# Address precomputation in the ring-buffer load/store loops, and the wait that guards the rewrite of the scaled weights in a fused GroupNorm, MLP and patch-filter kernel

A Trainium2 kernel in raw Bass, reviewed for correctness before it was run.

## The reference

~~~python
import numpy as np
import jax
import jax.numpy as jnp
def _softmax(x, axis=-1):
    return jax.nn.softmax(x, axis=axis)
def _gelu(x):
    return jax.nn.gelu(x, approximate=True)
def _silu(x):
    return jax.nn.silu(x)
def _sigmoid(x):
    return jax.nn.sigmoid(x)
def _layernorm(x, axis=-1, eps=1e-5):
    m = jnp.mean(x, axis=axis, keepdims=True)
    v = jnp.var(x, axis=axis, keepdims=True)
    return (x - m) / jnp.sqrt(v + eps)
def _scatter_add(tgt, idx, src, axis=0):
    return tgt.at[idx].add(src)
def _segment_sum(src, seg, n):
    return jax.ops.segment_sum(src, seg, n)
kernel_name = 'mk_conv_preact_d1_conv_nchw64_92bac9'
def setup_inputs(seed: int = 0):
    np.random.seed(seed)
    _w = jnp.asarray
    def _rec_inputs():
        import jax
        import jax.numpy as jnp
        _gk = jax.random.key(seed)
        x = -0.000125 + 0.9999 * jax.random.normal(jax.random.fold_in(_gk, 1), (8, 64, 256, 256), jnp.float32)
        return x
    x = _rec_inputs()
    def _L0_conv_setup():
        import jax, jax.numpy as jnp
        import numpy as np
        P = 4
        key = jax.random.key(seed)
        k = jax.random.split(key, 6)
        B, C, H, W, HID = (8, 64, 256, 256, 256)
        return {'x': jax.random.normal(k[0], (B, C, H, W), dtype=jnp.float32), 'w1': jax.random.normal(k[1], (HID, C), dtype=jnp.float32) * 0.05, 'b1': jax.random.normal(k[2], (HID,), dtype=jnp.float32) * 0.05, 'w2': jax.random.normal(k[3], (C, HID), dtype=jnp.float32) * 0.05, 'b2': jax.random.normal(k[4], (C,), dtype=jnp.float32) * 0.05, 'cweight': jax.random.normal(k[5], (P, P // 2 + 1, C, 2), dtype=jnp.float32)}
    _L0_conv_all = _L0_conv_setup()
    _L0_conv_in = {k: v for k, v in _L0_conv_all.items() if k in ('w1', 'b1', 'w2', 'b2', 'cweight', )}
    del _L0_conv_all
    return {
        "x": x,
        "L0_conv_w1": _L0_conv_in["w1"],
        "L0_conv_b1": _L0_conv_in["b1"],
        "L0_conv_w2": _L0_conv_in["w2"],
        "L0_conv_b2": _L0_conv_in["b2"],
        "L0_conv_cweight": _L0_conv_in["cweight"],
    }
def reference(x, L0_conv_w1, L0_conv_b1, L0_conv_w2, L0_conv_b2, L0_conv_cweight):
    import jax
    import jax.numpy as jnp
    def _L0_conv_ref(x, w1, b1, w2, b2, cweight):
        import jax, jax.numpy as jnp
        import numpy as np
        P = 4
        h = jnp.einsum('bchw,oc->bohw', x, w1) + b1[None, :, None, None]
        h = jax.nn.gelu(h, approximate=False)
        y = jnp.einsum('bchw,oc->bohw', h, w2) + b2[None, :, None, None]
        b, c, H, W = y.shape
        y = y.reshape(b, c, H // P, P, W // P, P).transpose(0, 2, 4, 3, 5, 1)
        yf = jnp.fft.rfft2(y.astype(jnp.float32), axes=(3, 4), norm='ortho')
        w = cweight[..., 0] + 1j * cweight[..., 1]
        yf = yf * w
        y = jnp.fft.irfft2(yf, s=(P, P), axes=(3, 4), norm='ortho')
        y = y.transpose(0, 5, 1, 3, 2, 4).reshape(b, c, H, W)
        return y.astype(x.dtype)
    def _gn(v, G=32, eps=1e-5):
        B_, C_, H_, W_ = v.shape
        g = v.reshape(B_, G, C_ // G, H_, W_)
        m = jnp.mean(g, axis=(2, 3, 4), keepdims=True)
        s = jnp.var(g, axis=(2, 3, 4), keepdims=True)
        return ((g - m) / jnp.sqrt(s + eps)).reshape(v.shape)
    def _ln_c(v, eps=1e-6):
        m = jnp.mean(v, axis=1, keepdims=True)
        s = jnp.var(v, axis=1, keepdims=True)
        return (v - m) / jnp.sqrt(s + eps)
    def _ln_t(v, eps=1e-5):
        m = jnp.mean(v, axis=-1, keepdims=True)
        s = jnp.var(v, axis=-1, keepdims=True)
        return (v - m) / jnp.sqrt(s + eps)
    def _to_tokens(v):
        B_, C_, H_, W_ = v.shape
        return v.reshape(B_, C_, H_ * W_).transpose(0, 2, 1)
    def _from_tokens(t, like):
        B_, C_, H_, W_ = like.shape
        return t.transpose(0, 2, 1).reshape(B_, C_, H_, W_)
    x = x + _L0_conv_ref(_gn(x), L0_conv_w1, L0_conv_b1, L0_conv_w2, L0_conv_b2, L0_conv_cweight)
    return x
_drawn_inputs = setup_inputs
def setup_inputs(seed=0):
    import zlib
    import numpy as np
    out = dict(_drawn_inputs(seed))
    spreads = {}
    factors = {}
    for name, (base, spread) in spreads.items():
        noise = np.random.default_rng([zlib.crc32(name.encode()), seed]).standard_normal(out[name].shape)
        drawn = base * np.exp(spread * noise) if base else spread * noise
        out[name] = jnp.asarray(drawn.astype(out[name].dtype))
    for name, factor in factors.items():
        out[name] = (out[name] * factor).astype(out[name].dtype)
    return out
~~~

## The kernel before

This version failed with a data race:

~~~text
RaceCondition: Single-core race (core 0)
WRITE(w1hi) without proper synchronization with prior op READ(w1hi) which is PE instruction #1491, but this WRITE is only synchronized with PE instructions through #1486.
Prior Instruction I-1625 :  PE Matmult out=[dt.float32@hps_set:[[2048, 128], [1, 512]]] in=[dt.float32r@xlo_set+512:[[1024, 64], [1, 512]], dt.float32r@w1hi_set:[[256, 64], [1, 128]]] start_tensor_calc=False stop_tensor_calc=True tile_size=(64, 128) tile_position=(0, 0) 
Current Instruction I-953 : DVE TensorCopy wait:S[chain]>=29 out=[dt.float32r@w1hi_set:[[256, 128], [1, 256]]] in=[dt.float32@w1s_set:[[256, 128], [1, 256]]]  update:S[chain]++1
~~~

~~~python
from contextlib import ExitStack
import numpy as np
import concourse.bass as bass
from concourse import mybir
F32 = mybir.dt.float32
F32R = mybir.dt.float32r
ALU = mybir.AluOpType
ACT = mybir.ActivationFunctionType
B, C, H, W, HID = 8, 64, 256, 256, 256
PATCH = 4
GROUPS = 32
EPS = 1e-5
P = 128
KH = HID // P
NI = 2
ROWS = 2 * PATCH
UW = ROWS // NI * W
CW = UW // 2
UNITS = H // ROWS
PAIRS = UNITS // 2
RING = UNITS + 4
NQ = 2 * (W // PATCH)
STAT = 6
CONSTS = 7
NORM_STEPS = 15
TAPS = 16
def filter_tables():
    table = np.zeros((NI, 24, 2 * TAPS))
    r = np.arange(PATCH)
    for u in range(PATCH):
        for v in range(PATCH // 2 + 1):
            for z in range(2):
                angle = 2 * np.pi * (u * r[:, None] + v * r[None, :]) / PATCH
                taps = (np.cos(angle) if z == 0 else -np.sin(angle)) / PATCH**2
                if v == 1:
                    taps = 2 * taps
                for n in range(TAPS):
                    al, be, t, to = (n >> 3) & 1, (n >> 2) & 1, (n >> 1) & 1, n & 1
                    for i in range(NI):
                        for other in range(2):
                            io = i ^ other
                            d, e = (io - i) & 1, (to - t) & 1
                            sign = (-1) ** (al * (io < i) + be * (to < t))
                            k = sum((-1) ** (al * a + be * s) * taps[d + 2 * a, e + 2 * s]
                                    for a in range(2) for s in range(2))
                            table[i, u * 6 + v * 2 + z, other * TAPS + n] = sign * k / 4
    return np.round(table * 64) / 64
def program(nc, x, w1t, b1t, w2t, b2t, cwt, table, masks, out):
    ctx = ExitStack()
    with ctx:
        def sb(name, shape, dt=F32):
            return ctx.enter_context(nc.sbuf_tensor(name, shape, dt))
        def ps(name, shape):
            return ctx.enter_context(nc.psum_tensor(name, shape, F32))
        def sem(name):
            return ctx.enter_context(nc.semaphore(name))
        ring = sb("ring", [P, RING, UW])
        xhi = sb("xhi", [P, 2, CW], F32R)
        xlo = sb("xlo", [P, 2, CW], F32R)
        hid = sb("hid", [P, 2, KH, NI, CW])
        ycopy = sb("ycopy", [P, 2 * W])
        eo = sb("eo", [P, 2, UW // 2])
        vin = sb("vin", [P, 2, 2, 2, NQ])
        zcopy = sb("zcopy", [P, UW // 2])
        gj = sb("gj", [P, 2, 2, 2, NQ])
        conv = sb("conv", [P, UW])
        taps = sb("taps", [P, TAPS, P])
        w1 = sb("w1", [P, HID])
        w1s = sb("w1s", [P, HID])
        w1hi = sb("w1hi", [P, HID], F32R)
        w1lo = sb("w1lo", [P, HID], F32R)
        w2 = sb("w2", [P, KH, C])
        b1 = sb("b1", [P, KH])
        b2 = sb("b2", [P, 1])
        cw = sb("cw", [24, C])
        tab = sb("tab", [24, NI, 2 * TAPS])
        mask = sb("mask", [P, 2, P])
        diag = sb("diag", [P, 2 * TAPS])
        stats = sb("stats", [P, UNITS, 2 * STAT])
        mv = sb("mv", [P, 2])
        part = sb("part", [P, 1])
        swapped = sb("swapped", [P, 1])
        rows = sb("rows", [P, 1])
        buddy = sb("buddy", [P, 1])
        mean = sb("mean", [P, 1])
        var = sb("var", [P, 1])
        rstd = sb("rstd", [P, 1])
        nhalf = sb("nhalf", [P, 1])
        hps = ps("hps", [P, KH, NI, CW])
        yps = ps("yps", [P, 2, CW])
        zps = ps("zps", [P, 2, 2, 2, NQ])
        consts_in = sem("consts_in")
        x_in = [sem("x_in0"), sem("x_in1")]
        x_out = [sem("x_out0"), sem("x_out1")]
        diag_ready = sem("diag_ready")
        diag_copied = sem("diag_copied")
        taps_made = sem("taps_made")
        staged = sem("staged")
        scaled = sem("scaled")
        mm1_done = sem("mm1_done")
        gelu_done = sem("gelu_done")
        mm2_done = sem("mm2_done")
        ycopied = sem("ycopied")
        y_read = sem("y_read")
        v_ready = sem("v_ready")
        z_ready = sem("z_ready")
        zcopied = sem("zcopied")
        z_read = sem("z_read")
        conv_ready = sem("conv_ready")
        added = sem("added")
        xhi_done = sem("xhi_done")
        chain = sem("chain")
        var_ready = sem("var_ready")
        rstd_ready = sem("rstd_ready")
        stats_done = sem("stats_done")
        x_v = x.rearrange("n c (u r i) w -> n u i c r w", r=ROWS // NI, i=NI)
        out_v = out.rearrange("n c (u r i) w -> n u i c r w", r=ROWS // NI, i=NI)
        block = ctx.enter_context(nc.Block())
        @block.sync
        def _(sp):
            def load(pair, k):
                u = 2 * (pair % PAIRS) + k
                slot = (2 * pair + k) % RING
                for i in range(NI):
                    sp.dma_start(
                        ring[i * C:(i + 1) * C, bass.ds(slot, 1), :].rearrange("c o (r w) -> c (o r) w", w=W),
                        x_v[pair // PAIRS, u, i]).then_inc(x_in[k], 16)
            def store(pair, k):
                u = 2 * (pair % PAIRS) + k
                slot = (2 * pair + k) % RING
                for i in range(NI):
                    sp.dma_start(
                        out_v[pair // PAIRS, u, i],
                        ring[i * C:(i + 1) * C, bass.ds(slot, 1), :].rearrange("c o (r w) -> c (o r) w", w=W),
                    ).then_inc(x_out[k], 16)
            for k in range(2):
                load(0, k)
            for dst, src in ((w1, w1t), (w2, w2t), (b1, b1t), (b2, b2t), (cw, cwt), (tab, table), (mask, masks)):
                sp.dma_start(dst[:], src).then_inc(consts_in, 16)
            with sp.Fori(1, RING // 2) as pair:
                for k in range(2):
                    sp.wait_ge(x_in[k], 32 * pair)
                    load(pair, k)
            with sp.Fori(0, B * PAIRS - RING // 2) as pair:
                for k in range(2):
                    sp.wait_ge(added, 2 * pair + k + 2)
                    store(pair, k)
                    sp.wait_ge(x_out[k], 32 * pair + 32)
                    sp.wait_ge(x_in[k], 32 * pair + 32 * (RING // 2))
                    load(pair + RING // 2, k)
            with sp.Fori(B * PAIRS - RING // 2, B * PAIRS) as pair:
                for k in range(2):
                    sp.wait_ge(added, 2 * pair + k + 2)
                    sp.wait_ge(x_out[k], 32 * pair)
                    store(pair, k)
            for k in range(2):
                sp.wait_ge(x_out[k], 32 * B * PAIRS)
        @block.gpsimd
        def _(pool):
            def rstd_of_image(n):
                pool.wait_ge(var_ready, n + 1)
                nc.gpsimd.tensor_tensor(rstd[:], var[:], nhalf[:], ALU.pow).then_inc(rstd_ready, 1)
            def add_unit(g):
                slot = ring[:, bass.ds(g % RING, 1), :].rearrange("p o (b j w) -> p (o b) j w", b=2, j=2)
                pool.wait_ge(conv_ready, g + 1)
                nc.gpsimd.tensor_tensor(slot, slot, conv[:].rearrange("p (j b w) -> p b j w", j=2, b=2),
                                        ALU.add).then_inc(added, 1)
            pool.sem_inc(added, 1)
            rstd_of_image(0)
            with pool.Fori(0, UNITS - 2) as g:
                add_unit(g)
            rstd_of_image(1)
            with pool.Fori(1, B - 1) as n:
                with pool.Fori(0, UNITS) as u:
                    add_unit(UNITS * n + u - 2)
                rstd_of_image(n + 1)
            with pool.Fori(UNITS * (B - 1) - 2, UNITS * B) as g:
                add_unit(g)
        @block.scalar
        def _(act):
            def gelu(c, par):
                for k in range(KH):
                    act.wait_ge(mm1_done, KH * c + k + 1)
                    nc.scalar.activation(hid[:, par, k], hps[:, k], ACT.Gelu,
                                         bias=b1[:, k:k + 1]).then_inc(gelu_done, 1)
            def copy_y(g):
                act.wait_ge(mm2_done, 2 * g + 2)
                nc.scalar.activation(ycopy[:].rearrange("p (b w) -> p b w", b=2), yps[:, :, W:2 * W],
                                     ACT.Identity, bias=b2[:, 0:1]).then_inc(ycopied, 1)
            def copy_z(g):
                act.wait_ge(z_ready, g + 1)
                nc.scalar.copy(zcopy[:], zps[:, 1].rearrange("p a b q -> p (a b q)")).then_inc(zcopied, 1)
            act.wait_ge(consts_in, 16 * CONSTS)
            for c in range(3):
                gelu(c, c % 2)
            copy_y(0)
            with act.Fori(1, UNITS * B - 1) as g:
                gelu(2 * g + 1, 1)
                copy_z(g - 1)
                gelu(2 * g + 2, 0)
                copy_y(g)
            last = UNITS * B - 1
            gelu(2 * last + 1, 1)
            copy_z(last - 1)
            copy_y(last)
            copy_z(last)
        @block.vector
        def _(dve):
            V = nc.vector
            def make_taps():
                dve.wait_ge(consts_in, 16 * CONSTS)
                dve.wait_ge(diag_ready, 1)
                V.tensor_copy(diag[:], zps[:, 0, 0, 0, 0:2 * TAPS]).then_inc(diag_copied, 1)
                dve.wait_ge(diag_copied, 1)
                for n in range(TAPS):
                    same = V.tensor_scalar(taps[:, n], mask[:, 0], diag[:, n:n + 1], None, ALU.mult)
                same.then_inc(taps_made, 1)
                dve.wait_ge(taps_made, 1)
                for n in range(TAPS):
                    other = V.scalar_tensor_tensor(taps[:, n], mask[:, 1], diag[:, TAPS + n:TAPS + n + 1],
                                                   taps[:, n], ALU.mult, ALU.add)
                other.then_inc(taps_made, 1)
            def statistics(pair, v, k):
                dve.wait_ge(x_in[k], 32 * pair + 32)
                for h in range(2):
                    last = V.bn_stats(stats[:, bass.ds(2 * v + k, 1), h * STAT:(h + 1) * STAT],
                                      ring[:, bass.ds((2 * pair + k) % RING, 1), h * CW:(h + 1) * CW])
                return last
            def normalisation(n):
                step = [0]
                def then(ins):
                    step[0] += 1
                    ins.then_inc(chain, 1)
                    dve.wait_ge(chain, NORM_STEPS * n + step[0])
                def group_sum():
                    V.tensor_copy(swapped[0:C], part[C:P])
                    then(V.tensor_copy(swapped[C:P], part[0:C]))
                    then(V.tensor_tensor(rows[:], part[:], swapped[:], ALU.add))
                    then(V.stream_shuffle(buddy[:], rows[:], [m ^ 1 for m in range(32)]))
                    then(V.tensor_tensor(rows[:], rows[:], buddy[:], ALU.add))
                then(V.bn_aggr(mv[:], stats[:].rearrange("p u s -> p (u s)")))
                then(V.tensor_copy(part[:], mv[:, 0:1]))
                group_sum()
                then(V.tensor_scalar(mean[:], rows[:], 0.25, None, ALU.mult))
                then(V.tensor_tensor(part[:], mv[:, 0:1], mean[:], ALU.subtract))
                then(V.scalar_tensor_tensor(part[:], part[:], part[:], mv[:, 1:2], ALU.mult, ALU.add))
                group_sum()
                V.tensor_scalar(var[:], rows[:], 0.25, EPS, ALU.mult, ALU.add).then_inc(var_ready, 1)
                dve.wait_ge(rstd_ready, n + 1)
                then(V.tensor_scalar(w1s[:], w1[:], rstd[:], None, ALU.mult))
                if not isinstance(n, int):
                    dve.wait_ge(mm1_done, 2 * KH * UNITS * n)
                then(V.tensor_copy(w1hi[:], w1s[:]))
                V.tensor_tensor(w1lo[:], w1s[:], w1hi[:].bitcast(F32), ALU.subtract).then_inc(scaled, 1)
                assert step[0] == NORM_STEPS
            def rows_of(g, par):
                return ring[:, bass.ds(g % RING, 1), par * CW:(par + 1) * CW].rearrange("p o f -> p (o f)")
            def stage_hi(g, par, first=False):
                if not first:
                    dve.wait_ge(mm1_done, KH * (2 * g + par - 1))
                V.tensor_scalar(xhi[:, par], rows_of(g, par), mean[:], None,
                                ALU.subtract).then_inc(xhi_done, 1)
            def stage_lo(g, par):
                dve.wait_ge(xhi_done, 2 * g + par + 1)
                V.scalar_tensor_tensor(xlo[:, par], rows_of(g, par), mean[:],
                                       xhi[:, par].bitcast(F32),
                                       ALU.subtract, ALU.subtract).then_inc(staged, 1)
            def sums_over_j(g):
                dve.wait_ge(ycopied, g + 1)
                for alpha, op in enumerate((ALU.add, ALU.subtract)):
                    last = V.scalar_tensor_tensor(eo[:, alpha].rearrange("p (b w) -> p b w", b=2), yps[:, :, 0:W],
                                                  b2[:, 0:1], ycopy[:].rearrange("p (b w) -> p b w", b=2),
                                                  ALU.add, op)
                last.then_inc(y_read, 1)
            def sums_over_s(g):
                dve.wait_ge(y_read, g + 1)
                e = eo[:].rearrange("p a (q s t) -> p s a t q", s=2, t=2)
                V.tensor_tensor(vin[:, 0], e[:, 0], e[:, 1], ALU.add)
                V.tensor_tensor(vin[:, 1], e[:, 0], e[:, 1], ALU.subtract).then_inc(v_ready, 1)
            def back_over_alpha(g):
                dve.wait_ge(zcopied, g + 1)
                z1 = zcopy[:].rearrange("p (a b q) -> p a b q", a=2, b=2)
                V.tensor_tensor(gj[:, 0], zps[:, 0], z1, ALU.add)
                V.tensor_tensor(gj[:, 1], zps[:, 0], z1, ALU.subtract).then_inc(z_read, 1)
            def back_over_beta(g):
                dve.wait_ge(z_read, g + 2)
                dve.wait_ge(added, g + 1)
                o = conv[:].rearrange("p (j q s t) -> p s j t q", j=2, s=2, t=2)
                V.tensor_tensor(o[:, 0], gj[:, :, 0], gj[:, :, 1], ALU.add)
                V.tensor_tensor(o[:, 1], gj[:, :, 0], gj[:, :, 1], ALU.subtract).then_inc(conv_ready, 1)
            def unit(g, more=(), stage=True, back=True):
                sums_over_j(g)
                if stage:
                    stage_hi(g + 2, 0)
                sums_over_s(g)
                if stage:
                    stage_lo(g + 2, 0)
                if back:
                    back_over_alpha(g - 1)
                for statistic in more[:1]:
                    statistics(*statistic)
                if back:
                    back_over_beta(g - 1)
                for statistic in more[1:]:
                    last = statistics(*statistic)
                if stage:
                    stage_hi(g + 2, 1)
                    stage_lo(g + 2, 1)
                elif len(more) > 1:
                    return last
            def inner_pair(pair, v, following, first=False):
                for k in range(2):
                    unit(2 * pair + k, more=[(pair + PAIRS, v, k)] if following else [], back=not (first and k == 0))
            def last_pair(pair, n, following):
                g = 2 * pair
                if following:
                    unit(g, more=[(pair + PAIRS, PAIRS - 1, k) for k in range(2)], stage=False).then_inc(stats_done, 1)
                    dve.wait_ge(stats_done, n + 2)
                    normalisation(n + 1)
                    for par in range(2):
                        stage_hi(g + 2, par)
                        stage_lo(g + 2, par)
                    unit(g + 1)
                else:
                    unit(g, stage=False)
                    unit(g + 1, stage=False)
            dve.sem_inc(z_read, 1)
            V.memset(nhalf[:], -0.5)
            make_taps()
            with dve.Fori(0, PAIRS - 1) as pair:
                for k in range(2):
                    statistics(pair, pair, k)
            statistics(PAIRS - 1, PAIRS - 1, 0)
            statistics(PAIRS - 1, PAIRS - 1, 1).then_inc(stats_done, 1)
            dve.wait_ge(stats_done, 1)
            normalisation(0)
            for g in range(2):
                for par in range(2):
                    stage_hi(g, par, first=g == 0)
                    stage_lo(g, par)
            inner_pair(0, 0, True, first=True)
            with dve.Fori(1, PAIRS - 1) as v:
                inner_pair(v, v, True)
            last_pair(PAIRS - 1, 0, True)
            with dve.Fori(1, B - 1) as n:
                with dve.Fori(0, PAIRS - 1) as v:
                    inner_pair(PAIRS * n + v, v, True)
                last_pair(PAIRS * n + PAIRS - 1, n, True)
            with dve.Fori(0, PAIRS - 1) as v:
                inner_pair(PAIRS * (B - 1) + v, v, False)
            last_pair(PAIRS * B - 1, B - 1, False)
            back_over_alpha(UNITS * B - 1)
            back_over_beta(UNITS * B - 1)
        @block.tensor
        def _(pe):
            T = nc.tensor
            def mm1(c, par):
                pe.wait_ge(staged, c + 1)
                for k in range(KH):
                    if not (isinstance(c, int) and c == 0):
                        pe.wait_ge(gelu_done, KH * (c - 1) + k + 1)
                    for n, (a, b) in enumerate(((w1hi, xhi), (w1lo, xhi), (w1hi, xlo))):
                        for i in range(NI):
                            rows = slice(i * C, (i + 1) * C)
                            last = T.matmul(hps[:, k, i], a[rows, k * P:(k + 1) * P], b[rows, par],
                                            start=n == 0, stop=n == 2)
                    last.then_inc(mm1_done, 1)
            def mm2(c, par):
                pe.wait_ge(gelu_done, KH * c + KH)
                for k in range(KH):
                    for i in range(NI):
                        last = T.matmul(yps[i * C:(i + 1) * C, par], w2[:, k], hid[:, par, k, i],
                                        start=k == 0, stop=k == KH - 1)
                last.then_inc(mm2_done, 1)
            def conv_matmuls(g):
                pe.wait_ge(v_ready, g + 1)
                pe.wait_ge(z_read, g + 1)
                for al in range(2):
                    for be in range(2):
                        for to in range(2):
                            for t in range(2):
                                last = T.matmul(zps[:, al, be, to], taps[:, al * 8 + be * 4 + t * 2 + to],
                                                vin[:, be, al, t], start=t == 0, stop=t == 1)
                last.then_inc(z_ready, 1)
            pe.wait_ge(consts_in, 16 * CONSTS)
            for i in range(NI):
                last = T.matmul(zps[i * C:(i + 1) * C, 0, 0, 0, 0:2 * TAPS], cw[:], tab[:, i], start=True, stop=True)
            last.then_inc(diag_ready, 1)
            pe.wait_ge(scaled, 1)
            mm1(0, 0)
            mm1(1, 1)
            mm2(0, 0)
            mm1(2, 0)
            mm2(1, 1)
            pe.wait_ge(taps_made, 2)
            with pe.Fori(1, UNITS * B - 1) as g:
                mm1(2 * g + 1, 1)
                pe.wait_ge(y_read, g)
                mm2(2 * g, 0)
                conv_matmuls(g - 1)
                pe.wait_ge(scaled, (g + 1) // UNITS + 1)
                mm1(2 * g + 2, 0)
                mm2(2 * g + 1, 1)
            last_unit = UNITS * B - 1
            mm1(2 * last_unit + 1, 1)
            pe.wait_ge(y_read, last_unit)
            mm2(2 * last_unit, 0)
            conv_matmuls(last_unit - 1)
            mm2(2 * last_unit + 1, 1)
            conv_matmuls(last_unit)
def kernel(x, L0_conv_w1, L0_conv_b1, L0_conv_w2, L0_conv_b2, L0_conv_cweight):
    import concourse.bacc as bacc
    from concourse.bass_utils import run_bass_kernel_spmd
    w1t = np.asarray(L0_conv_w1).T
    eye = np.eye(P, dtype=np.float32)
    arrays = {
        "x": np.asarray(x),
        "w1t": np.concatenate([w1t] * NI),
        "b1t": np.asarray(L0_conv_b1).reshape(KH, P).T,
        "w2t": np.asarray(L0_conv_w2).T.reshape(KH, P, C).transpose(1, 0, 2),
        "b2t": np.concatenate([np.asarray(L0_conv_b2)] * NI)[:, None],
        "cwt": np.asarray(L0_conv_cweight).transpose(0, 1, 3, 2).reshape(24, C),
        "table": filter_tables().transpose(1, 0, 2).astype(np.float32),
        "masks": np.stack([eye, np.roll(eye, C, axis=1)], axis=1),
    }
    arrays = {name: np.ascontiguousarray(a) for name, a in arrays.items()}
    nc = bacc.Bacc("TRN2", target_bir_lowering=False, num_devices=1)
    args = [nc.dram_tensor(name, a.shape, mybir.dt.from_np(a.dtype), kind="ExternalInput").ap()
            for name, a in arrays.items()]
    out = nc.dram_tensor("out", (B, C, H, W), F32, kind="ExternalOutput").ap()
    program(nc, *args, out)
    result = run_bass_kernel_spmd(nc, [arrays], core_ids=[0])
    return result.results[0]["out"]
~~~

## The change

The kernel folds GroupNorm's rstd into `w1` once per image. It splits weights and activations into hi/lo float32r parts, and streams 8-row units through a 36-slot SBUF ring across all engines. This version makes every image after the first wait for the previous image's first-layer matmuls before `w1hi` and `w1lo` are rewritten, whether the image index is a Python integer or a loop value. It also computes the image, unit and slot indices on the sync engine with `snap` before the semaphore waits, so that each DMA can be issued as soon as its wait is met.

~~~diff
--- before.py
+++ after.py
@@ -117,43 +117,42 @@
         out_v = out.rearrange("n c (u r i) w -> n u i c r w", r=ROWS // NI, i=NI)
         block = ctx.enter_context(nc.Block())
         @block.sync
         def _(sp):
-            def load(pair, k):
-                u = 2 * (pair % PAIRS) + k
-                slot = (2 * pair + k) % RING
+            def place(pair, k):
+                values = (pair // PAIRS, 2 * (pair % PAIRS) + k, (2 * pair + k) % RING)
+                return [v if isinstance(v, int) else sp.snap(v) for v in values]
+            def rows_of_ring(slot, i):
+                return ring[i * C:(i + 1) * C, bass.ds(slot, 1), :].rearrange("c o (r w) -> c (o r) w", w=W)
+            def load(n, u, slot, k):
                 for i in range(NI):
-                    sp.dma_start(
-                        ring[i * C:(i + 1) * C, bass.ds(slot, 1), :].rearrange("c o (r w) -> c (o r) w", w=W),
-                        x_v[pair // PAIRS, u, i]).then_inc(x_in[k], 16)
-            def store(pair, k):
-                u = 2 * (pair % PAIRS) + k
-                slot = (2 * pair + k) % RING
+                    sp.dma_start(rows_of_ring(slot, i), x_v[n, u, i]).then_inc(x_in[k], 16)
+            def store(n, u, slot, k):
                 for i in range(NI):
-                    sp.dma_start(
-                        out_v[pair // PAIRS, u, i],
-                        ring[i * C:(i + 1) * C, bass.ds(slot, 1), :].rearrange("c o (r w) -> c (o r) w", w=W),
-                    ).then_inc(x_out[k], 16)
+                    sp.dma_start(out_v[n, u, i], rows_of_ring(slot, i)).then_inc(x_out[k], 16)
             for k in range(2):
-                load(0, k)
+                load(*place(0, k), k)
             for dst, src in ((w1, w1t), (w2, w2t), (b1, b1t), (b2, b2t), (cw, cwt), (tab, table), (mask, masks)):
                 sp.dma_start(dst[:], src).then_inc(consts_in, 16)
             with sp.Fori(1, RING // 2) as pair:
                 for k in range(2):
+                    there = place(pair, k)
                     sp.wait_ge(x_in[k], 32 * pair)
-                    load(pair, k)
+                    load(*there, k)
             with sp.Fori(0, B * PAIRS - RING // 2) as pair:
                 for k in range(2):
+                    done, following = place(pair, k), place(pair + RING // 2, k)
                     sp.wait_ge(added, 2 * pair + k + 2)
-                    store(pair, k)
+                    store(*done, k)
                     sp.wait_ge(x_out[k], 32 * pair + 32)
                     sp.wait_ge(x_in[k], 32 * pair + 32 * (RING // 2))
-                    load(pair + RING // 2, k)
+                    load(*following, k)
             with sp.Fori(B * PAIRS - RING // 2, B * PAIRS) as pair:
                 for k in range(2):
+                    done = place(pair, k)
                     sp.wait_ge(added, 2 * pair + k + 2)
                     sp.wait_ge(x_out[k], 32 * pair)
-                    store(pair, k)
+                    store(*done, k)
             for k in range(2):
                 sp.wait_ge(x_out[k], 32 * B * PAIRS)
         @block.gpsimd
         def _(pool):
@@ -247,9 +246,9 @@
                 group_sum()
                 V.tensor_scalar(var[:], rows[:], 0.25, EPS, ALU.mult, ALU.add).then_inc(var_ready, 1)
                 dve.wait_ge(rstd_ready, n + 1)
                 then(V.tensor_scalar(w1s[:], w1[:], rstd[:], None, ALU.mult))
-                if not isinstance(n, int):
+                if not (isinstance(n, int) and n == 0):
                     dve.wait_ge(mm1_done, 2 * KH * UNITS * n)
                 then(V.tensor_copy(w1hi[:], w1s[:]))
                 V.tensor_tensor(w1lo[:], w1s[:], w1hi[:].bitcast(F32), ALU.subtract).then_inc(scaled, 1)
                 assert step[0] == NORM_STEPS
~~~

## The check

The check is the build for the chip, then a run in the instruction-level simulator with its race detector on. The run must end, and the outputs must be finite and agree with the reference within bounds. The ways it can end:

A. it passes
B. a data race: two accesses to the same memory (SBUF, PSUM or DRAM) that nothing orders, a PSUM bank conflict among them
C. a semaphore race: a wait that different increments can meet, or an increment or clear that is not ordered with a wait and can change what the wait sees
D. deadlock or hang: instructions wait on each other for ever, whether the build finds the cycle, the simulator stops, or the run times out
E. NaN or inf turns up in an output or on the way
F. wrong values: finite, but they differ from the reference by more than the check allows
G. a read of memory that was never written or still holds another tile's data, or an access out of bounds
H. the build refuses the kernel: no space, an operand or instruction that the hardware rules do not allow, or a check of the builder such as low-precision accumulation
I. the chip stops the program with an error

## The review, before the run

**Rewrite of `w1hi`/`w1lo` (the reported race).**
- `last_pair(PAIRS - 1, 0, True)` calls `normalisation(1)` with a Python int, so the old guard skipped the wait. The new guard skips it only for n == 0.
- For n = 1 the wait is `mm1_done >= 2*2*32 = 128`. Chunks 0..63 at two increments each make exactly 128, so every image-0 read of both halves is covered.
- `w1lo` is written later on the same engine. Readers of the new weights, from `mm1(64)` on, wait `scaled >= (31+1)//32+1 = 2`.

**Does the new wait deadlock?** DVE stops after unit 30, and PE must still finish `mm1(63)`.
- It needs `staged >= 64`. Units 0..29 staged units 2..31 and the prologue staged 0 and 1, which gives 64.
- It needs gelu of chunk 62. On ACT that follows `copy_z(29)`, which needs `conv_matmuls(29)`: `v_ready >= 30` and `z_read >= 30`, both met by unit 29.
- PE at g=30 needs `y_read >= 30` (met) and `scaled >= 1` (met).
- Nothing here depends on DVE moving past the wait.
- Later, `sums_over_j(31)` needs `copy_y(31)`, which follows `gelu(64)` on ACT. Unit 32 is staged before `unit(g + 1)`, so that closes as well.
- For loop values of n the shape is the same, with thresholds 256, 384 and so on.

**Other semaphores.**
- `NORM_STEPS`: 1+1+4+3+4+2 = 15 calls of `then`, matching the assert.
- `stats_done` is n+2 after `last_pair(n)`. `var_ready` and `rstd_ready` advance once per image.
- Pool adds units 0..29, then 30..221 in six blocks of 32, then 222..255. Each `rstd_of_image` follows the last unit DVE released.
- `added` and `z_read` each start one ahead, and their waits `g + 1` and `g + 2` account for it.
- `stage_hi` waits `KH * (c - 1)`, which is the completion of chunk c-2, the last user of that parity.

**Sync engine.**
- The order of waits and DMAs is unchanged.
- Before each new load, `x_in[k]` is waited to its full count: `32*pair`, then `32*pair + 32*18`. `x_out[k]` is full before a slot is reloaded. No partial count can satisfy a wait.
- `(2*(pair+18)+k) % 36` equals the stored slot, so `following` names the slot just drained.
- The largest indices are image 7, unit 31 and slot 35. `place(0, k)` stays plain ints.
- Snapped values are recomputed each trip and read in sync program order, so none goes stale.

**PSUM.** `hps` takes 4 banks, `yps` 2 and `zps` 2, which is all 8. Groups in one `zps` bank run start to stop one after another. The two `yps` halves are in different quadrants; the Trainium skill's PSUM page says the written bits are cleared per bank and quadrant, so their starts do not interfere. Engine sharing of `yps` and `zps` is ordered by `ycopied`, `y_read`, `zcopied` and `z_read`.

**Numerics.**
- Group statistics average four equal-count rows: two parities and the partner channel `m ^ 1`. Then `(m - mean)^2 + var` is averaged.
- The filter taps match a 4x4 circular convolution with 1/16 scale and doubled v = 1. The sign factors match the carry for `io < i` and `to < t`, and 1/4 covers both inverse transforms.
- Table entries are multiples of 1/64, so rounding is harmless. `conv` in (j b w) order matches the add.
- The three-term hi/lo product keeps the first layer accurate.

**Least trusted place.** `sp.snap(v)` is applied to composite expressions, and its results index `bass.ds(slot, 1)` and `x_v[n, u, i]`. If `snap` refused expressions, the build would refuse the kernel. The second loop holds up to 12 snapped values, which looks affordable. After that comes code past the first image, which the failed run never reached; its indices repeat image 0's pattern.

Chances: A 75%, B 6%, C 2%, D 3%, E 1%, F 4%, G 1%, H 7%, I 1%.

Forecast: A

## The result

The version failed with a data race.

~~~text
RaceCondition: Single-core race (core 0)
WRITE(gj) without proper synchronization with prior op READ(gj) which is DVE instruction #3766, but this WRITE is only synchronized with DVE instructions through #3764.
Prior Instruction I-1539 : DVE TensorTensor out=[dt.float32@conv_set+2:[[1024, 128], [512, 2], [1, 2], [4, 128]]] in=[dt.float32@gj_set:[[1024, 128], [512, 2], [1, 256]], dt.float32@gj_set+256:[[1024, 128], [512, 2], [1, 256]]] op=AluOpType.subtract  update:S[conv_ready]++1
Current Instruction I-1541 : DVE TensorTensor wait:S[zcopied]>=256 out=[dt.float32@gj_set:[[1024, 128], [1, 512]]] in=[dt.float32@zps_set:[[1024, 128], [1, 512]], dt.float32@zcopy_set:[[512, 128], [1, 512]]] op=AluOpType.add 
~~~

## The repair

A later version passed the same check. Against the failing version:

~~~diff
--- before.py
+++ after.py
@@ -348,6 +348,7 @@
             with dve.Fori(0, PAIRS - 1) as v:
                 inner_pair(PAIRS * (B - 1) + v, v, False)
             last_pair(PAIRS * B - 1, B - 1, False)
+            dve.wait_ge(conv_ready, UNITS * B - 1)
             back_over_alpha(UNITS * B - 1)
             back_over_beta(UNITS * B - 1)
         @block.tensor
~~~

## Why

**Where it breaks.** The race is on the DVE queue after the last loop. `last_pair(PAIRS * B - 1, B - 1, False)` ends with `unit(g + 1, stage=False)`, which is unit 255. Its last call is `back_over_beta(254)`, whose two instructions read `gj`. The next call is `back_over_alpha(UNITS * B - 1)`. Its first instruction, `V.tensor_tensor(gj[:, 0], zps[:, 0], z1, ALU.add)`, overwrites part of `gj`.

The only wait between the two is `dve.wait_ge(zcopied, g + 1)`, which is the `S[zcopied]>=256` in the report.

**What that wait proves.** `zcopied` reaches 256 with `copy_z(255)`, which waits for `z_ready >= 256` from `conv_matmuls(255)`. That waits for `v_ready >= 256` and `z_read >= 256`.
- `z_read` starts one ahead through `dve.sem_inc(z_read, 1)`, so it reaches 256 at the second instruction of `back_over_alpha(254)`.
- `v_ready` reaches 256 earlier still, in `sums_over_s(255)`.
- The waits inside `back_over_beta(254)` add nothing newer: `z_read >= 256` is the same instruction, and `added >= 255` goes back to `back_over_beta(253)`.

**The numbers.** DVE instructions up to and including `back_over_beta(254)`, without waits and semaphore operations:
- memset and `make_taps`: 1 + 33
- statistics: 256 × 2 = 512
- normalisation: 8 × 19 = 152
- staging: 512 × 2 = 1024
- the two `sums_over` steps: 256 × 4 = 1024
- the two `back_over` steps, units 0 to 254: 255 × 4 = 1020

The sum is 3766, the number the tool gives the prior read. So #3766 is the subtract of `back_over_beta(254)` and #3765 its add. #3764 is the second instruction of `back_over_alpha(254)`, exactly where the report says the synchronisation stops.

**Why earlier units are clean.** Elsewhere a later DVE instruction is waited on by DVE itself before the next `back_over_alpha`. In each `unit`, `sums_over_s` waits for `y_read >= g + 1`, which `sums_over_j(g)` raises after the previous `back_over_beta`. In the units that stage, `stage_lo` does the same through `xhi_done`. Those waits exist for `eo` and `xhi`, and protect `gj` as a by-product. The tail calls `back_over_alpha` without a `unit` around it, so none of them stands there.

**The repair.** `dve.wait_ge(conv_ready, UNITS * B - 1)` waits for 255. `back_over_beta` raises `conv_ready` once per unit, so 255 is the subtract of unit 254. Both reads of `gj` are then complete before the write issues. This orders the two accesses; it does not merely quiet the check, and the repaired version passed.

**What is unrelated.** The tail is the same in the version before the change. That version was stopped by the `w1hi` race, which its report places at PE instruction #1491, long before the tail. The new guard `if not (isinstance(n, int) and n == 0):` evidently closed that race, since this run got past all eight normalisations without reporting it. The `place`/`snap` rewrite on the sync engine touches neither `gj` nor the DVE queue.

The evidence does not show whether the failing version's output would have been numerically right.

## On a chip

Nothing shown settles it. The Trainium skill's VectorE page ("VectorE: DVE Perf Modes") measures stale data when a DVE instruction reads what the one before it wrote with no semaphore between them, but gives no measurement for this case, an instruction overwriting what the one before it is reading. The missing order is real in the code; harm on silicon is neither demonstrated nor ruled out by anything shown.

## The review in hindsight

The review never examined `gj`. It wrote "Engine sharing of `yps` and `zps` is ordered by `ycopied`, `y_read`, `zcopied` and `z_read`", which covers sharing between engines, and did not ask what orders two DVE instructions on a single-buffered SBUF tensor. It named the unreached code as the next place to distrust, but left it at "its indices repeat image 0's pattern". Indices may repeat, but the order of calls does not: the last two DVE calls stand outside any `unit`.

Setting `back_over_beta(254)` beside `back_over_alpha(255)` and asking which wait proves `conv_ready` 255 would have shown that none does. The `zcopied` chain ends at `z_read`, raised one call too early. The first report was itself a race, and it had stopped the run in the first part of the work, so 6% for B was low.

The analysis of `normalisation(1)` (threshold 128, no deadlock) is consistent with this run, which got past that point.

## What to carry to other kernels

In hand-synchronised code, check a single-buffered tensor between two DVE instructions too: the race detector wants a wait or an explicit drain that proves the earlier access complete. Where a loop is safe only because a wait for another buffer falls in between, recheck every prologue and epilogue that calls the same helpers in a shorter sequence. After fixing a first race, treat everything the stopped run did not reach as unchecked.
